# A change to a kernel

A Trainium2 kernel in Tile for eight cores. Each change is traced through the code before it is run; then its result is given, and at the end why.

## The inputs

From the reference program:

~~~python
kernel_name = 'mk_xattn_ffn_d1_seqx_r2_aa3513'
~~~

The reference program's inputs, by name, type and shape, before any split over the cores:

~~~text
x: bfloat16 [8, 512, 512]
ctx_1024: bfloat16 [8, 77, 512]
L0_xattn_Wq: bfloat16 [512, 512]
L0_xattn_bq: bfloat16 [512]
L0_xattn_Wk: bfloat16 [512, 512]
L0_xattn_bk: bfloat16 [512]
L0_xattn_Wv: bfloat16 [512, 512]
L0_xattn_bv: bfloat16 [512]
L0_xattn_Wo: bfloat16 [512, 512]
L0_xattn_bo: bfloat16 [512]
L0_ffn_ln1_weight: bfloat16 [512]
L0_ffn_ln1_bias: bfloat16 [512]
L0_ffn_ln2_weight: bfloat16 [512]
L0_ffn_ln2_bias: bfloat16 [512]
L0_ffn_qkv_weight: bfloat16 [768, 512]
L0_ffn_proj_weight: bfloat16 [512, 512]
L0_ffn_router_weight: bfloat16 [512, 8]
L0_ffn_moe_w1: bfloat16 [8, 512, 1024]
L0_ffn_moe_w2: bfloat16 [8, 1024, 512]
~~~

## The kernel

This version passes the check below. Parts that the changes do not touch are left out, as marked.

~~~python
import math
import concourse.bass as bass
from concourse import mybir
from concourse.masks import make_identity
from concourse.replica_groups import get_dma_mask_from_physical, logical_to_physical_core_id
AF = mybir.ActivationFunctionType
OP = mybir.AluOpType
F32 = mybir.dt.float32
BF = mybir.dt.bfloat16
F16 = mybir.dt.float16
I32 = mybir.dt.int32
U32 = mybir.dt.uint32
ET = mybir.EngineType
AX = mybir.AxisListType
GROUP = [list(range(8))]
EPS = 1e-5
CAP = 1280.0
NEG = -1.0e30
SCALE = 1.0 / (32.0 ** 0.5)
HALF = 256
RLO, RHI = 1.0e-33, 1.0e25
def input_shard_spec():
    return {}
def kernel(tc, ins, outs):
    nc = tc.nc
    out = outs[0]
    V, S, G, PE = nc.vector, nc.scalar, nc.gpsimd, nc.tensor
# ... lines 28 to 201 left out
    with (
        tc.sbuf_pool(name="const", bufs=1) as cp,
        tc.sbuf_pool(name="wts", bufs=1) as wp,
        tc.sbuf_pool(name="keep", bufs=1) as kp,
        tc.psum_pool(name="ps", bufs=1) as pp,
    ):
        nbank = [0]
        def bank(dtype=F32, n=512, i=None):
            if i is None:
                nbank[0] = (nbank[0] + 1) % 8
                i = nbank[0]
            return pp.tile([128, n], dtype, name=f"b{i}")
        ident = cp.tile([128, 128], BF, name="ident")
        make_identity(nc, ident[:])
        ones = cp.tile([128, 128], BF, name="ones")
        V.memset(ones[:], 1.0)
        tri = cp.tile([128, 128], BF, name="tri")
        V.memset(tri[:], 1.0)
        mhalf = cp.tile([128, 4], F32, name="mhalf")
        V.memset(mhalf[:], -0.5)
        mall = cp.tile([77, 8, 3, 4], BF, name="mall")
        V.memset(mall[:], 1.0)
        fall = cp.tile([128, 8, 8], F32, name="fall")
        V.memset(fall[:], 1.0)
        rows = kp.tile([24, 128], BF, name="rows")
        xt = kp.tile([128, 4, 512], BF, name="xt")
        resid = kp.tile([128, 4, 512], F32, name="resid")
        x1 = kp.tile([128, 4, 512], F32, name="x1")
        hid = kp.tile([128, 4, 512], F32, name="hid")
        mvc = kp.tile([128, 4, 2], F32, name="mvc")
        rc = kp.tile([128, 4], F32, name="rc")
        rwl = kp.tile([128, 4, 8], BF, name="rwl")
        rwb = kp.tile([128, 8], F32, name="rwb")
        euler = kp.tile([128, 4, 1], F32, name="euler")
        V.memset(euler[:], math.e)
        z = kp.tile([128, 4, 512], BF, name="z")
        vecs = kp.tile([128, 24], F32, name="vecs")
        rw = kp.tile([128, 4, 8], BF, name="rw")
        lg = kp.tile([128, 4, 8], F32, name="lg")
        m8 = kp.tile([128, 4, 8], F32, name="m8")
        ix8 = kp.tile([128, 4, 8], U32, name="ix8")
        flag = kp.tile([1, 1], I32, name="flag")
        fcnt = kp.tile([128, 1], BF, name="fcnt")
        fall8 = kp.tile([128, 1], BF, name="fall8")
        def warm(n, i):
            b = bank(i=i)
            for _ in range(n):
                PE.matmul(b[:], ident[:], ones[:].unsqueeze(1).to_broadcast([128, 4, 128]), start=True, stop=True)
        with tc.sbuf_pool(name="A", bufs=1) as ap_, tc.manual_schedule(engines={ET.PE, ET.DVE, ET.Activation, ET.Pool, ET.SP}):
            a1_cm = tc.sbuf_pool(name="A1", bufs=1)
            a1 = a1_cm.__enter__()
            ctx = a1.tile([77, 512], BF, name="ctx")
            wk = a1.tile([128, 4, 512], BF, name="wA")
            wv = ap_.tile([128, 4, 512], BF, name="wB")
            wq = a1.tile([128, 4, 512], BF, name="wq")
            bvb = ap_.tile([128, 512], BF, name="bvb")
            bob = ap_.tile([128, 512], BF, name="bob")
            qkvr = a1.tile([128, 6, 512], BF, name="qkvr")
            def wview(n):
                return ins[n].rearrange("(k p) d -> p k d", p=128)
# ... lines 262 to 267 left out
            nc.sync.dma_start(wk[:], wview("L0_xattn_Wk"))
            nc.sync.dma_start(ctx[:], ins["ctx_1024"][bass.ds(pid, 1), :, :].rearrange("a k d -> (a k) d"))
            nc.sync.dma_start(xt[:], x_rows[:, bass.ds(pid * 4, 4), :])
            nc.sync.dma_start(wv[:], wview("L0_xattn_Wv"))
            nc.sync.dma_start(wq[:], wview("L0_xattn_Wq"))
            for g in range(4):
                nc.sync.dma_start(qkvr[32 * g : 32 * g + 32, :, :], qv[g])
            KW = 4 * 77
            kva = a1.tile([128, 8, KW + 528], BF, name="kva")
            cc_cm = tc.collective(replica_groups=GROUP, shared_outs=[kva[:]], sems=1)
            cc = cc_cm.__enter__()
            kvm = a1.tile([128, KW + 528], BF, name="kvm")
# ... lines 280 to 283 left out
            maskX = cp.tile([77, 12], BF, name="maskX")
            pid_p = G.partition_id()
            G.tensor_copy(maskX[:], mall[:, bass.ds(pid_p, 1), :, :].rearrange("p a b c -> p (a b c)"))
            pi = cp.tile([128, 1], I32, name="pi")
            G.iota(pi[:], pattern=[[0, 1]], base=0, channel_multiplier=1)
            cs = a1.tile([128, 8, 16], F32, name="cs")
            G.iota(cs[:], pattern=[[1, 8], [0, 16]], base=16, channel_multiplier=0, allow_small_or_imprecise_dtypes=True)
            cil = a1.tile([128, 8, 16], F32, name="cil")
            G.iota(cil[:], pattern=[[0, 8], [1, 16]], base=0, channel_multiplier=0, allow_small_or_imprecise_dtypes=True)
            brow = ap_.tile([128, 768], BF, name="brow")
# ... lines 294 to 299 left out
            ctxT = a1.tile([128, 4, 77], BF, name="ctxT")
            b = bank(BF, 1024, i=1)
            for k in range(4):
                PE.transpose(b[:, k * 128 : k * 128 + 77], ctx[:, k * 128 : k * 128 + 128], ident[0:77, 0:77])
            S.copy(ctxT[:], b[:, 0:512].rearrange("p (k c) -> p k c", k=4)[:, :, 0:77])
            b = bank(i=2)
            for m in range(4):
                for k in range(4):
                    PE.matmul(b[:, m * 77 : m * 77 + 77], wk[:, k, m * 128 : m * 128 + 128], ctxT[:, k, :], start=(k == 0), stop=(k == 3))
            mva = ap_.tile([128, 4, 2], F32, name="mva")
            ra = ap_.tile([128, 4], F32, name="ra")
            def xstats(t):
                st = ap_.tile([128, 6], F32, name=f"sta{t}")
                V.bn_stats(st[:], xt[:, t, :])
                V.bn_aggr(mva[:, t, :], st[:])
                if t == 3:
                    V.tensor_scalar(ra[:], mva[:, :, 1], EPS, None, op0=OP.add)
                    G.tensor_tensor(ra[:], ra[:], mhalf[:], op=OP.pow)
            def xnorm(t):
                xn = a1.tile([128, 512], BF, name=f"xn{t}")
                V.tensor_scalar(xn[:], xt[:, t, :], mva[:, t, 0:1], ra[:, t : t + 1], op0=OP.subtract, op1=OP.mult)
                return xn
# ... lines 322 to 339 left out
            wo = ap_.tile([128, 4, 512], BF, name="wB")
            prr = a1.tile([128, 4, 512], BF, name="wA")
# ... lines 342 to 345 left out
            def fetch(e):
                a = w1s[e] = wp.tile([128, 4, 1024], BF, name=f"w1{e % 6}")
                nc.sync.dma_start(a[:], ins["L0_ffn_moe_w1"][e].rearrange("(k p) f -> p k f", p=128))
                c = w2s[e] = wp.tile([128, 8, 512], BF, name=f"w2{e % 6}")
                nc.sync.dma_start(c[:], ins["L0_ffn_moe_w2"][e].rearrange("(k p) f -> p k f", p=128))
            for e in range(6):
                fetch(e)
            xnT = a1.tile([128, 4, 128, 4], BF, name="xnT")
            for t in range(4):
                xn = xn0 if t == 0 else xnorm(t)
                b = bank(BF, 1024, i=4 + t)
                for k in range(4):
                    PE.transpose(b[:, k * 128 : k * 128 + 128], xn[:, k * 128 : k * 128 + 128], ident[:])
                S.copy(xnT[:, :, :, t], b[:, 0:512].rearrange("p (k c) -> p k c", k=4))
            QT = a1.tile([128, 4, 512], BF, name="QT")
            WT = ap_.tile([128, 4, 6, 128], BF, name="WT")
            WTu = a1.tile([128, 4, 6, 128], BF, name="WTu")
            l1bc = ap_.tile([128, 4], BF, name="l1bc")
# ... lines 364 to 367 left out
            iota1 = cp.tile([128, HALF], F16, name="iota1")
            G.iota(iota1[:], pattern=[[1, HALF]], base=1, channel_multiplier=0, allow_small_or_imprecise_dtypes=True)
            iota512 = cp.tile([128, 512], F16, name="iota512")
            G.iota(iota512[:], pattern=[[1, 512]], base=0, channel_multiplier=0, allow_small_or_imprecise_dtypes=True)
            iota8 = cp.tile([128, 8], F32, name="iota8")
            G.iota(iota8[:], pattern=[[1, 8]], base=0, channel_multiplier=0, allow_small_or_imprecise_dtypes=True)
            G.affine_select(fall[:], fall[:], pattern=[[1, 8], [-1, 8]], compare_op=OP.is_gt, fill=0.0, base=0, channel_multiplier=0)
            less = cp.tile([128, 8], F32, name="less")
            G.tensor_copy(less[:], fall[:, bass.ds(pid_p, 1), :].rearrange("p a b -> p (a b)"))
            pf = cp.tile([128, 1], F32, name="pf")
            maskL = ap_.tile([128, 128], BF, name="maskL")
            maskR = ap_.tile([128, 128], BF, name="maskR")
            def masks():
                pr = cp.tile([128, 1], I32, name="pr")
                V.tensor_scalar(pr[:], pi[:], 31, None, op0=OP.bitwise_and)
                prf = cp.tile([128, 2], F32, name="prf")
# ... lines 384 to 386 left out
                lt = a1.tile([128, 128], F32, name="lt")
# ... lines 388 to 395 left out
            aoT = ap_.tile([128, 4, 512], BF, name="aoT")
            rall = ap_.tile([128, 8, 16], F32, name="rall")
            PT = ap_.tile([128, 4, 512], BF, name="PT")
            env = {}
            def copy(eng, o, i):
                (S.copy if eng == "S" else V.tensor_copy)(o, i)
            def scaled(eng, o, i, w):
                if eng == "S":
                    S.activation(o, i, AF.Copy, scale=w)
                else:
                    V.tensor_scalar(o, i, w, None, op0=OP.mult)
            def keep_warm(b, n):
                for _ in range(n):
                    PE.matmul(b, ident[:], ones[:].unsqueeze(1).to_broadcast([128, 4, 128]), start=True, stop=True)
            def transposes(o, src, n=4):
                for k in range(n):
                    PE.transpose(o[:, k * 128 : k * 128 + 128], src(k), ident[:])
# ... lines 413 to 426 left out
            def f32banks(key, bs, w):
                env[key] = [bank(i=i) for i in bs]
                keep_warm(env[key][0][:], w)
                return env[key]
            def bfbank(key, bs, w):
                env[key] = bank(BF, 1024, i=bs[0])
                if w:
                    keep_warm(env[key][:].bitcast(F32), w)
                return env[key]
            def ptile(sp):
                if ("p", sp) not in env:
                    env["p", sp] = (a1.tile([128, 6, 512], BF, name="qkvr") if sp % 2 else a1.tile([128, 4, 512], BF, name="wq"))[0:77, 0:4, :]
                return env["p", sp]
            def x_step(op, ix, eng, bs, w):
                m = int(ix) if ix else 0
                if op == "q":
                    (b,) = f32banks(("q", m), bs, w)
                    for k in range(4):
                        PE.matmul(b[:], wq[:, k, m * 128 : m * 128 + 128], xnT[:, k, :, :].rearrange("p c t -> p (c t)"), start=(k == 0), stop=(k == 3))
                elif op == "qe":
                    b = env["q", m][0]
                    if eng == "V":
                        V.tensor_scalar(QT[:, m, :], b[:], bq[:, m : m + 1], None, op0=OP.add)
                    else:
                        S.activation(QT[:, m, :], b[:], AF.Identity, bias=bq[:, m : m + 1])
                elif op == "wt":
                    transposes(bfbank(("wt", m), bs, w), lambda c: qkvr[:, c, m * 128 : m * 128 + 128], 6)
                elif op == "wu":
                    copy(eng, WTu[:, m, :, :].rearrange("p c d -> p (c d)"), env["wt", m][:, 0:768])
                elif op == "ws":
                    scaled(eng, WT[:, m, :, :].rearrange("p c d -> p (c d)"), env["wt", m][:, 0:768], l1w[:, m : m + 1])
# ... lines 458 to 491 left out
                elif op == "xn":
                    env["ao", m] = a1.tile([128, 512], BF, name=f"xn{m}")
# ... lines 494 to 496 left out
                elif op == "xv":
                    copy(eng, aoT[:, :, m * 128 : m * 128 + 128], env["xt", m][:, 0:512].rearrange("p (m c) -> p m c", m=4))
                elif op == "pt":
                    transposes(bfbank(("pt", m), bs, w), lambda o: prr[:, o, m * 128 : m * 128 + 128])
                elif op == "pe":
                    copy(eng, PT[:, m, :], env["pt", m][:, 0:512])
                elif op == "bi" and m < 3:
                    (b,) = f32banks(("bi", m), bs, w)
                    c0, n = [(0, 4), (4, 2)][m - 1]
                    for k in range(4):
                        PE.matmul(b[0:1, 0 : n * 128], l1bc[:, k : k + 1], WTu[:, k, c0 : c0 + n, :].rearrange("p c d -> p (c d)"), start=(k == 0), stop=(k == 3))
                elif op == "be" and m < 3:
                    c0, n = [(0, 4), (4, 2)][m - 1]
                    copy(eng, brow[0:1, c0 * 128 : (c0 + n) * 128], env["bi", m][0][0:1, 0 : n * 128])
                elif op == "rl":
                    env["l2bb"] = ap_.tile([128, 512], BF, name="bvb")
# ... lines 513 to 525 left out
            xTs = kp.tile([128, 4, 512], BF, name="xt")
            h1 = hid
            mvb = ap_.tile([128, 4, 2], F32, name="mvb")
            rb = ap_.tile([128, 4, 2], F32, name="rb")
            nmr = ap_.tile([128, 4], F32, name="nmr")
            VS = a2.tile([128, 4, 4, 33], BF, name="VS")
            V.memset(VS[:, :, :, 32:33], 1.0)
            def p_step(op, ix, eng, bs, w):
                t = int(ix or 0)
                if op == "b2":
                    env["back2"] = [bank(i=i) for i in bs]
                    for b in env["back2"]:
                        keep_warm(b[:], w)
                elif op == "gt":
                    gelu = kp.tile([128, 1], F32, name="gelu")
                    S.activation(gelu[:], mhalf[:, 0:1], AF.Gelu_apprx_tanh)
                elif op == "wo":
                    (b,) = f32banks(("wo", t), bs, w)
                    for k in range(4):
                        PE.matmul(b[:], aoT[:, k, bass.ds(t, 128, step=4)], wo[:, k, :], start=(k == 0), stop=(k == 3))
                elif op == "wp":
                    V.tensor_tensor(x1[:, t, :], env["wo", t][0][:], x1[:, t, :], op=OP.add)
                    st = ap_.tile([128, 6], F32, name=f"stb{t}")
                    V.bn_stats(st[:], x1[:, t, :])
                    V.bn_aggr(mvb[:, t, :], st[:])
                    V.tensor_scalar(rb[:, t, 0:1], mvb[:, t, 1:2], EPS, None, op0=OP.add)
                    V.tensor_scalar(rb[:, t, 1:2], mvb[:, t, 1:2], 1.0 + EPS, EPS * EPS, op0=OP.mult, op1=OP.add)
                elif op == "pw":
                    G.tensor_tensor(rb[:, t, :], rb[:, t, :], mhalf[:, 0:2], op=OP.pow)
                elif op == "ln":
                    env["ln", t] = a2.tile([128, 512], BF, name=f"ln1{t}")
# ... lines 557 to 559 left out
                elif op == "hid":
                    if eng == "S":
                        S.activation(hid[:, t, :], x1[:, t, :], AF.Identity, scale=rb[:, t, 0:1], bias=nmr[:, t : t + 1])
                    else:
                        G.tensor_scalar(hid[:, t, :], x1[:, t, :], mvb[:, t, 0:1], rb[:, t, 0:1], op0=OP.subtract, op1=OP.mult)
                elif op == "lt":
                    transposes(bfbank(("lt", t), bs, w), lambda k: env["ln", t][:, k * 128 : k * 128 + 128])
                elif op == "le":
                    env["lnT", t] = a2.tile([128, 4, 128], BF, name=f"lnT{t}")
                    copy(eng, env["lnT", t][:].rearrange("p k c -> p (k c)"), env["lt", t][:, 0:512])
                elif op == "qa":
                    (b,) = f32banks(("qa", t), bs, w)
# ... lines 572 to 583 left out
                elif op == "ka":
                    copy(eng, qkT[:, t, 0:4, :].rearrange("p c d -> p (c d)"), env["qa", t][0][:])
                elif op == "kb":
                    copy(eng, qkT[:, t, 4, :], env["qb", t][0][:, 0:128])
                    copy(eng, VS[:, t, :, 0:32], env["qb", t][0][:, 128:256].rearrange("p (g d) -> p g d", g=4))
                elif op == "sc":
                    b4 = f32banks(("sc", t), bs, w)
# ... lines 591 to 594 left out
                elif op == "ex":
                    env["pu", t] = a2.tile([128, 4, 512], BF, name=f"pu{t}")
# ... lines 597 to 608 left out
                elif op == "nm":
                    env["so", t] = a2.tile([128, 512], BF, name=f"ap{t}")
                    normalise(env["av", t], 4 + t, env["so", t], 1)
                elif op == "no":
                    env["so", t] = a2.tile([128, 512], BF, name=f"ap{t}")
# ... lines 614 to 616 left out
                elif op == "ae":
                    env["ao2", t] = a2.tile([128, 4, 128], BF, name=f"ao2{t}")
                    copy(eng, env["ao2", t][:].rearrange("p k c -> p (k c)"), env["at", t][:, 0:512])
                elif op == "pj":
                    (b,) = f32banks(("pj", t), bs, w)
                    for m in range(4):
                        PE.matmul(b[:], env["ao2", t][:, m, :], PT[:, m, :], start=(m == 0), stop=(m == 3))
                elif op == "hp":
                    p_step("ha", ix, eng, bs, w)
                    p_step("hs", ix, eng, bs, w)
                elif op == "ha":
                    V.tensor_tensor(h1[:, t, :], env["pj", t][0][:], hid[:, t, :], op=OP.add)
                elif op == "hs":
                    st = kp.tile([128, 6], F32, name=f"stc{t}")
                    V.bn_stats(st[:], h1[:, t, :])
                    V.bn_aggr(mvc[:, t, :], st[:])
                    V.tensor_scalar(rc[:, t : t + 1], mvc[:, t, 1:2], EPS, None, op0=OP.add)
                elif op == "fa":
# ... lines 635 to 646 left out
                elif op == "ze":
                    env["xT", t] = xTs[:, t, :].rearrange("p (k c) -> p k c", k=4)
                    copy(eng, xTs[:, t, :], env["zt", t][:, 0:512])
                elif op == "lm":
                    if ("lm", t // 2) not in env:
# ... lines 652 to 665 left out
            qkT = a2.tile([128, 4, 5, 128], BF, name="qkT")
            fin_ = a2.tile([128, 128], BF, name="fin_")
# ... lines 668 to 671 left out
        def exact():
            with tc.sbuf_pool(name="F", bufs=1) as fp:
                def load_w(n, src):
                    w = fp.tile([128, 4, 512], BF, name=n)
                    nc.sync.dma_start(w[:], wview(src))
                    return w
                def soft(sc, p, h, k, scale, out_):
                    mx = fp.tile([128, 16], F32, name="mx")
                    V.tensor_reduce(mx[0:p, 0:h], sc, axis=AX.X, op=OP.max)
                    V.tensor_tensor(sc, sc, mx[0:p, 0:h].unsqueeze(2).to_broadcast([p, h, k]), op=OP.subtract)
                    S.activation(sc, sc, AF.Exp, scale=scale)
                    V.tensor_reduce(mx[0:p, 0:h], sc, axis=AX.X, op=OP.add)
                    V.reciprocal(mx[0:p, 0:h], mx[0:p, 0:h])
                    V.tensor_tensor(out_, sc, mx[0:p, 0:h].unsqueeze(2).to_broadcast([p, h, k]), op=OP.mult)
                def norm(o, i):
                    st = fp.tile([128, 6], F32, name="fst")
                    mv = fp.tile([128, 2], F32, name="fmv")
                    r = fp.tile([128, 1], F32, name="fr")
                    V.bn_stats(st[:], i)
                    V.bn_aggr(mv[:], st[:])
                    V.tensor_scalar(r[:], mv[:, 1:2], EPS, None, op0=OP.add)
                    G.tensor_tensor(r[:], r[:], mhalf[:, 0:1], op=OP.pow)
                    V.tensor_scalar(o, i, mv[:, 0:1], r[:], op0=OP.subtract, op1=OP.mult)
                def flip(src, n=4, p=128, w=128):
                    b = bank(BF, 1024)
                    for k in range(n):
                        PE.transpose(b[0:w, k * 128 : k * 128 + p], src(k), ident[0:p, 0:p])
                    return b[0:w, 0 : n * 128].rearrange("q (k c) -> q k c", k=n)[:, :, 0:p]
                xt = kp.tile([128, 4, 512], BF, name="xt")
                nc.sync.dma_start(xt[:], x_rows[:, bass.ds(pid * 4, 4), :])
                fwq, fwk = load_w("fwq", "L0_xattn_Wq"), load_w("fwk", "L0_xattn_Wk")
                fwv, fwo = load_w("fwv", "L0_xattn_Wv"), load_w("fwo", "L0_xattn_Wo")
                fpr = load_w("fpr", "L0_ffn_proj_weight")
                fqr = fp.tile([128, 6, 512], BF, name="fqr")
                for g in range(4):
                    nc.sync.dma_start(fqr[32 * g : 32 * g + 32, :, :], qv[g])
                fbv, fbo = fp.tile([128, 512], BF, name="fbv"), fp.tile([128, 512], BF, name="fbo")
                nc.sync.dma_start(fbv[:], ins["L0_xattn_bv"][:].partition_broadcast(128))
                nc.sync.dma_start(fbo[:], ins["L0_xattn_bo"][:].partition_broadcast(128))
                lp = fp.tile([64, 4], F32, name="lp")
                tq = fp.tile([64, 1], I32, name="tq")
# ... lines 713 to 718 left out
                mA = fp.tile([64, 77], F32, name="mA")
                V.tensor_scalar(mA[:], iota512[0:64, 0:77], lp[:, 1:2], NEG, op0=OP.is_gt, op1=OP.mult)
                mi = fp.tile([128, 128], I32, name="mi")
                G.iota(mi[:], pattern=[[1, 128]], base=1024, channel_multiplier=-1)
                V.tensor_scalar(mi[:], mi[:], 15, None, op0=OP.bitwise_and)
                mB = fp.tile([128, 128], F32, name="mB")
# ... lines 725 to 727 left out
                fx = fp.tile([128, 4, 128, 4], BF, name="fx")
                for t in range(4):
                    xn = fp.tile([128, 512], BF, name="fxn")
                    norm(xn[:], xt[:, t, :])
                    S.copy(fx[:, :, :, t], flip(lambda k: xn[:, k * 128 : k * 128 + 128]))
                fq = fp.tile([128, 4, 512], BF, name="fq")
                for m in range(4):
# ... lines 735 to 738 left out
                fao = fp.tile([128, 4, 512], BF, name="fx")
                fsc = fp.tile([128, 16, 128], F32, name="fsc")
                fP = fp.tile([128, 16, 128], BF, name="fP")
                fPT = fp.tile([128, 16, 128], BF, name="fPT")
                for s in range(8):
                    cx = fp.tile([77, 512], BF, name="fcx")
                    nc.sync.dma_start(cx[:], ins["ctx_1024"][s])
                    cT = fp.tile([128, 4, 77], BF, name="fcT")
                    S.copy(cT[:], flip(lambda k: cx[:, k * 128 : k * 128 + 128], p=77))
                    kT, vv = fp.tile([128, 4, 77], BF, name="fkT"), fp.tile([77, 512], BF, name="fvv")
                    b = bank()
# ... lines 750 to 763 left out
                    for h8 in range(2):
                        S.copy(fPT[0:77, 8 * h8 : 8 * h8 + 8, 0:64], flip(lambda k: fP[0:64, 8 * h8 + k, 0:77], n=8, p=64, w=77))
                    b = bank()
                    for h in range(16):
                        PE.matmul(b[0:64, 32 * h : 32 * h + 32], fPT[0:77, h, 0:64], vv[:, 32 * h : 32 * h + 32], start=True, stop=True)
                    ao = fp.tile([64, 512], BF, name="fa")
                    V.tensor_copy(ao[:], b[0:64, :])
                    S.copy(fao[:, :, s * 64 : s * 64 + 64], flip(lambda k: ao[:, k * 128 : k * 128 + 128], p=64))
                fx1 = kp.tile([128, 4, 512], F32, name="x1")
                fh = kp.tile([128, 4, 512], F32, name="hid")
                for t in range(4):
                    b = bank()
                    for k in range(4):
                        PE.matmul(b[:], fao[:, k, bass.ds(t, 128, step=4)], fwo[:, k, :], start=(k == 0), stop=(k == 3))
                    V.tensor_tensor(fx1[:, t, :], b[:], fbo[:], op=OP.add)
                    V.tensor_tensor(fx1[:, t, :], fx1[:, t, :], xt[:, t, :], op=OP.add)
                    norm(fh[:, t, :], fx1[:, t, :])
                fWT, fPR = fp.tile([128, 4, 6, 128], BF, name="fWT"), fp.tile([128, 4, 512], BF, name="fwq")
                for k in range(4):
                    S.copy(fWT[:, k, :, :], flip(lambda c: fqr[:, c, k * 128 : k * 128 + 128], n=6))
                    S.copy(fPR[:, k, :].rearrange("p (o c) -> p o c", o=4), flip(lambda o: fpr[:, o, k * 128 : k * 128 + 128]))
                for t in range(4):
                    ln = fp.tile([128, 512], BF, name="fxn")
                    norm(ln[:], fh[:, t, :])
                    lT = fp.tile([128, 4, 128], BF, name="flT")
# ... lines 789 to 791 left out
                    qk = fp.tile([128, 5, 128], BF, name="fqk")
# ... lines 793 to 797 left out
                    vs = fp.tile([128, 128], BF, name="fvs")
# ... lines 799 to 808 left out
                    for h8 in range(2):
                        S.copy(fPT[:, 8 * h8 : 8 * h8 + 8, :], flip(lambda k: fP[:, 8 * h8 + k, :], n=8))
                    b = bank()
                    for h in range(16):
                        PE.matmul(b[:, 32 * h : 32 * h + 32], fPT[:, h, :], vs[:, 32 * (h // 4) : 32 * (h // 4) + 32], start=True, stop=True)
                    so_ = fp.tile([128, 512], BF, name="fso")
                    V.tensor_copy(so_[:], b[:])
                    sT = fp.tile([128, 4, 128], BF, name="flT")
                    S.copy(sT[:], flip(lambda k: so_[:, k * 128 : k * 128 + 128]))
                    b = bank()
                    for k in range(4):
# ... lines 820 to 823 left out
                    xT = fp.tile([128, 4, 128], BF, name="fxT")
# ... lines 825 to 833 left out
        def route_and_mix(direct):
            order = tc.manual_schedule(engines={ET.PE, ET.DVE, ET.Activation})
            order.__enter__()
            oh = kp.tile([128, 8, 8], F32, name="oh")
            lo = kp.tile([128, 8, 8], F32, name="lo")
            M = kp.tile([128, 4, 8], BF, name="M")
            oh4 = oh[:].rearrange("p (t i) e -> p t i e", i=2)
            Ms = kp.tile([128, 4, 8], BF, name="Ms")
            Ls = kp.tile([128, 2, 8], BF, name="Ls")
            dd = kp.tile([128, 4, 1], F32, name="dd")
            ee = kp.tile([128, 4, 1], F32, name="ee")
            R = kp.tile([128, 4, 8], F32, name="R")
            R4 = R[:].rearrange("p (a u) e -> p a u e", u=2)
            Re = kp.tile([128, 4, 8], F32, name="Re")
            cnt = [kp.tile([1, 8], I32, name=f"cnt{hf}") for hf in range(2)]
            pos = [kp.tile([1, 8], I32, name=f"pos{hf}") for hf in range(2)]
            off = kp.tile([128, 2, 8], F32, name="off")
            if not direct:
                p_step("b2", "", "P", [5, 6], 1)
            back2 = env["back2"]
            def late(*todo):
                if direct:
                    for step in todo:
                        p_step(*step)
            iob = iota8[:].unsqueeze(1).unsqueeze(1).to_broadcast([128, 2, 2, 8])
            def ixb(hf):
                return ix8[:, 2 * hf : 2 * hf + 2, 0:2].unsqueeze(3).to_broadcast([128, 2, 2, 8])
            def top2(hf):
                ts = slice(2 * hf, 2 * hf + 2)
                V.tensor_tensor(oh4[:, ts, :, :], iob, ixb(hf), op=OP.is_equal)
                V.tensor_tensor(M[:, ts, :], oh4[:, ts, 0, :], oh4[:, ts, 1, :], op=OP.add)
            def ranks(hf):
# ... lines 866 to 871 left out
                V.tensor_tensor(R[:, 2 * hf + 1, :], b[:, 0:8], m0, op=OP.add)
                V.tensor_scalar(cnt[hf][:], b[0:1, 8:16], 1.0, float(HALF), op0=OP.max, op1=OP.min)
                if hf == 0:
                    onehot(0, [0])
# ... lines 876 to 881 left out
            def before(hf):
                q = slice(4 * hf, 4 * hf + 4)
                lo4 = lo[:, q, :].rearrange("p (t i) e -> p t i e", i=2)
                V.tensor_tensor(lo4, iob, ixb(hf), op=(OP.is_gt, OP.is_lt)[hf])
                with nc.allow_low_precision("small whole numbers"):
                    V.tensor_reduce(Ls[:, hf, :], lo[:, q, :].rearrange("p w e -> p e w"), axis=AX.X, op=OP.add)
            def before_done(hf):
                b = bank(i=0)
                PE.matmul(b[:, 0:8], ones[:], Ls[:, hf, :], start=True, stop=True)
                env["before", hf] = b
            def offsets(hf):
                b = env["before", hf]
                V.tensor_copy(pos[hf][:], b[0:1, 0:8])
                V.tensor_copy(off[:, hf, :], b[:, 0:8])
            allc = kp.tile([128, 8, 16], BF, name="allc")
            def exchange():
                V.tensor_tensor(Ms[:, 2, :], Ms[:, 0, :], Ms[:, 1, :], op=OP.add)
                V.tensor_copy(Ms[:, 3, :], fcnt[:].to_broadcast([128, 8]))
                V.tensor_tensor(dd[:], m8[:, :, 1:2], m8[:, :, 0:1], op=OP.subtract)
                with tc.collective(replica_groups=GROUP, shared_outs=[allc[:]], sems=1) as cc:
                    (recv,) = cc.sems
                    inc = cc.remote_dma_broadcast_einops(allc[:], Ms[:, 2:4, :].rearrange("p a e -> p (a e)"), remote_sem=recv, repeat="R p e -> S p R e")
                    cc.wait_inc(recv, inc, acquire=[allc[:]])
                G.tensor_tensor(ee[:], euler[:], dd[:], op=OP.pow)
            TW = kp.tile([128, 4, 2, 2], BF, name="TW")
            sl = kp.tile([128, 4, 2], F32, name="sl")
            gw = kp.tile([128, 4, 2], F32, name="gw")
            pre = kp.tile([128, 4, 8], F32, name="pre")
            lsum = kp.tile([128, 8], F32, name="lsum")
            so = kp.tile([128, 4, 2, 8], F32, name="so")
            fsum = kp.tile([128, 1], F32, name="fsum")
            totb = kp.tile([128, 8], BF, name="totb")
            lessc = kp.tile([128, 8, 8], F32, name="lessc")
            def totals():
                with nc.allow_low_precision("small whole numbers"):
                    V.tensor_reduce(totb[:], allc[:, :, 0:8].rearrange("p r e -> p e r"), axis=AX.X, op=OP.add)
                V.tensor_tensor(lessc[:], allc[:, :, 0:8], less[:].unsqueeze(2).to_broadcast([128, 8, 8]), op=OP.mult)
                V.tensor_reduce(lsum[:], lessc[:].rearrange("p r e -> p e r"), axis=AX.X, op=OP.add)
                V.tensor_reduce(fsum[:], allc[:, :, 8], axis=AX.X, op=OP.add)
                V.tensor_scalar(fall8[:], fsum[:], 1023.5, None, op0=OP.is_lt)
            def gates(part):
                if part == 0:
                    V.tensor_tensor(R4, R4, off[:].unsqueeze(2).to_broadcast([128, 2, 2, 8]), op=OP.add)
                    V.tensor_tensor(so[:], oh4, R[:].unsqueeze(2).to_broadcast([128, 4, 2, 8]), op=OP.mult)
                    V.tensor_reduce(sl[:], so[:], axis=AX.X, op=OP.add)
# ... lines 927 to 939 left out
                else:
# ... lines 941 to 943 left out
                    V.tensor_tensor(so[:], oh4, pre[:].unsqueeze(2).to_broadcast([128, 4, 2, 8]), op=OP.mult)
                    ok = kp.tile([128, 4, 2], F32, name="ok")
                    V.tensor_reduce(ok[:], so[:], axis=AX.X, op=OP.add)
                    V.tensor_scalar(ok[:], ok[:], CAP, None, op0=OP.is_lt)
                    V.tensor_tensor(TW[:, :, :, 1], gw[:], ok[:], op=OP.mult)
            with tc.sbuf_pool(name="B", bufs=1) as bp:
                every = bp.tile([128, 8, 4, 512], BF, name="every")
                out_rows = out.rearrange("s (q r) d -> (s q) r d", r=32).rearrange("p (c t) d -> p c t d", t=4)
                skip = "the counts were clamped when they were stored"
                steps = [(0, e) for e in range(8)] + [(1, e) for e in range(7, -1, -1)]
                N = len(steps)
                st = [{} for _ in steps]
                W_ = 3 * HALF
                Y, SB, Wm, STs = [], [], [], []
                for i in range(2):
                    Wm.append(bp.tile([128, 4, HALF], BF, name=f"Wm{i}"))
                Y.append(bp.tile([128, 4, W_], BF, name="Y0"))
                STs.append(bp.tile([128, 8, 2, HALF], BF, name="ST0"))
                def reuse():
                    a, c = (kp.tile([128, 4, 512], F32, name=n)[:].rearrange("p t d -> p (t d)").bitcast(BF) for n in ("x1", "hid"))
                    Y.append(a[:, 0 : 4 * W_].rearrange("p (a c) -> p a c", a=4))
                    STs.append(c.rearrange("p (e u c) -> p e u c", e=8, u=2))
                    return kp.tile([128, 4, 512], BF, name="xt")
                def load(eng, cv, lo, hi):
                    _, v = nc.values_load_multi_w_load_instructions(cv, engines=[eng], min_val=lo, max_val=hi, skip_runtime_bounds_check_because=skip)
                    return v
                def sel(hf, e0, e1):
                    q = range(8 * hf + e0, 8 * hf + e1)
                    cv = cnt[hf][0:1, e0:e1]
                    for eng, et in ((PE, ET.PE), (V, ET.DVE), (S, ET.Activation)):
                        c = load(et, cv, 1, HALF)
                        for k in range(0, len(q), 4):
                            eng.move_shape([eng.shape_register(r) for r in q[k : k + 4]], [[(1, v), (HALF, 2)] if eng is S else [(1, v)] for v in c[k : k + 4]])
                        if eng is S and q.start == 0:
                            eng.move_shape([S.shape_register(16)], [[(1, c[0])]])
                    for n, (h, e) in enumerate(steps):
                        if h == hf and e0 <= e < e1:
                            k = 8 * hf + e
                            st[n].update(rp=PE.shape_register(k), rv=V.shape_register(k), rs=S.shape_register(k), rk=S.shape_register(16), e=e, hf=hf)
                            st[n]["ST"] = STs[hf][:, e, :, :]
                def place(hf):
                    for n, v in zip(range(8 * hf, 8 * hf + 8), load(ET.Activation, pos[hf][0:1, :], 0, 512)[:: 1 - 2 * hf]):
                        st[n]["off"] = v
                    if hf == 1:
                        for n, v in zip((N - 1, N - 2), load(ET.DVE, pos[1][0:1, 0:2], 0, 512)):
                            st[n]["offv"] = v
                def onehot(n, us=(0, 1)):
                    hf, e = steps[n]
                    for u in us:
                        V.tensor_scalar(STs[hf][:, e, u, :], iota1[:], Re[:, 2 * hf + u, e : e + 1], None, op0=OP.is_equal)
                def dispatch(n, kk, eng="V"):
                    d = st[n]
                    if kk == 0:
                        d["X"] = bp.tile([128, 4, HALF], BF, name=f"xe{n % 2}")
                    b = bank(i=(2, 7)[kk])
                    for k2 in range(2):
                        k = 2 * kk + k2
                        for u in range(2):
                            PE.matmul(
                                b[:, k2 * HALF : k2 * HALF + HALF].shape_from_register(d["rp"]), z[:, 2 * d["hf"] + u, k * 128 : k * 128 + 128],
                                d["ST"][:, u, :].shape_from_register(d["rp"]), start=(u == 0), stop=(u == 1),
                            )
                    for k2 in range(2):
                        k = 2 * kk + k2
                        if eng == "S":
                            S.activation(
                                d["X"][:, k, :].shape_from_register(d["rk"]), b[:, k2 * HALF : k2 * HALF + HALF].shape_from_register(d["rk"]),
                                AF.Identity, scale=l2w[:, k : k + 1], bias=l2b[:, k : k + 1],
                            )
                            continue
                        V.tensor_scalar(
                            d["X"][:, k, :].shape_from_register(d["rv"]), b[:, k2 * HALF : k2 * HALF + HALF].shape_from_register(d["rv"]),
                            l2w[:, k : k + 1], l2b[:, k : k + 1], op0=OP.mult, op1=OP.add,
                        )
                def fc1(n, ff):
                    d = st[n]
                    if ff == 0:
                        d["H"] = bp.tile([128, 8, HALF], BF, name=f"hT{n % 2}")
                    b = bank(i=3 + ff % 2)
                    for f2 in range(2):
                        f = 2 * ff + f2
                        for k in range(4):
                            PE.matmul(
                                b[:, f2 * HALF : f2 * HALF + HALF].shape_from_register(d["rp"]), w1s[d["e"]][:, k, f * 128 : f * 128 + 128],
                                d["X"][:, k, :].shape_from_register(d["rp"]), start=(k == 0), stop=(k == 3),
                            )
                    S.activation(
                        d["H"][:, 2 * ff : 2 * ff + 2, :].rearrange("p a b -> p (a b)").shape_from_register(d["rs"]),
                        b[:].shape_from_register(d["rs"]), AF.Gelu_apprx_tanh,
                    )
                def fc2(n, hh):
                    d = st[n]
                    b = back2[hh]
                    def keep(eng, off, a, c):
                        copy(eng, Y[d["hf"]][:, 2 * hh + a : 2 * hh + c, bass.ds(off, HALF)], b[:, a * HALF : c * HALF].rearrange("p (a c) -> p a c", a=c - a))
                    for h2 in range(2):
                        h = 2 * hh + h2
                        for f in range(8):
                            PE.matmul(
                                b[:, h2 * HALF : h2 * HALF + HALF].shape_from_register(d["rp"]), w2s[d["e"]][:, f, h * 128 : h * 128 + 128],
                                d["H"][:, f, :].shape_from_register(d["rp"]), start=(f == 0), stop=(f == 7),
                            )
                    if n >= N - 2 and hh == 1:
                        keep("V", d["offv"], 0, 1)
                        keep("S", d["off"], 1, 2)
                    else:
                        keep("S", d["off"], 0, 2)
                def packed(hf, u):
                    if u == 0:
                        SB.append(bp.tile([128, 2, 2, 512], BF, name="SB"))
                    for i in range(2):
                        V.tensor_scalar(SB[hf][:, u, i, :], iota512[:], sl[:, 2 * hf + u, i : i + 1], None, op0=OP.is_equal)
                def weigh(hf):
                    b = bank(i=0)
                    for blk in range(4):
                        for m in range(4):
                            u, i = divmod(m, 2)
                            PE.matmul(b[:, 2 * blk : 2 * blk + 2], SB[hf][:, u, i, blk * 128 : blk * 128 + 128], TW[:, 2 * hf + u, i, :], start=(m == 0), stop=(m == 3))
                    tk = bp.tile([128, 4, 2], F32, name=f"tk{hf}")
                    V.tensor_copy(tk[:], b[:, 0:8].rearrange("p (a c) -> p a c", c=2))
                    for blk in range(4):
                        G.tensor_scalar(Wm[hf][:, blk, :], iota512[:, 0:HALF], tk[:, blk, 0:1], tk[:, blk, 1:2], op0=OP.is_equal, op1=OP.mult)
                def turn(hf, blk, i, hs=range(4)):
                    if 0 in hs:
                        env["t", hf, blk] = bank(BF, 1024, i=i)
                    for h in hs:
                        PE.transpose(env["t", hf, blk][:, h * 128 : h * 128 + 128], Y[hf][:, h, blk * 128 : blk * 128 + 128], ident[:])
                def back(hf, blk, eng):
                    y = env["y", hf, blk] = env["ys"][:, blk, :]
                    copy(eng, y, env["t", hf, blk][:, 0:512])
                acc = {}
                def combine(hf, todo, last=False):
                    for u, blk in todo:
                        if blk == 0:
                            acc[u] = bank(i=u)
                        y = env["y", hf, blk]
                        PE.matmul(acc[u][:], Wm[hf][:, blk, u * 128 : u * 128 + 128], y, start=(blk == 0), stop=(blk == 3))
                    if last:
                        ts = (2 * hf, 2 * hf + 1)
                        with tc.collective(replica_groups=GROUP, shared_outs=[every[:, :, t, :] for t in ts], sems=4 if direct else 2, alternate_barrier_sems=direct) as cc:
                            fins = []
                            for u, t in enumerate(ts):
                                fin = bp.tile([128, 512], BF, name=f"fin{u}")
                                V.tensor_tensor(fin[:], acc[u][:], resid[:, t, :], op=OP.add)
                                fins.append(fin)
                            if direct:
                                to_first(cc, ts, fins)
                            else:
                                for u, t in enumerate(ts):
                                    inc = cc.remote_dma_broadcast_einops(every[:, :, t, :], fins[u][:], remote_sem=cc.sems[u], repeat="R p f -> S p R f")
                                    cc.wait_inc(cc.sems[u], inc, acquire=[every[:, :, t, :]])
                        if direct:
                            with tc.If(pid == 0):
                                for t in ts:
                                    for g in (slice(0, 4), slice(4, 8)):
                                        nc.sync.dma_start(out_rows[:, g, t, :], every[:, g, t, :])
                        else:
                            for t in ts:
                                nc.sync.dma_start(out_rows[:, :, t, :], every[:, :, t, :])
                def to_first(cc, ts, fins):
                    for arm in tc.SwitchCoreId([ET.Pool], n=128):
                        r = arm.logical % 8
                        chip = [logical_to_physical_core_id(arm.logical - r + k) for k in range(8)]
                        masks = [get_dma_mask_from_physical(p, chip[0]) for p in chip]
                        for u, t in enumerate(ts):
                            cc.remote_dma(
                                every[:, r, t, :], fins[u][:], remote_sem=cc.sems[2 * u + r // 4], pid=chip[0] % 8, routing_id=arm.pa.rid, dma_engine_mask=masks[r],
                            )
                        if r == 0:
                            for u, t in enumerate(ts):
                                for g in range(2):
                                    cc.wait_inc(cc.sems[2 * u + g], sum(bin(m).count("1") for m in masks[4 * g : 4 * g + 4]), acquire=[every[:, 4 * g : 4 * g + 4, t, :]])
                if True:
                    top2(0)
                    ranks(0)
                    sel(0, 0, 2)
                    dispatch(0, 0)
                    dispatch(0, 1, "S")
                    before(0)
                    dispatch(1, 0)
                    for n in range(N + 1):
                        nxt, one, two = n + 1 < N, n < N, 1 <= n
                        if nxt and n:
                            dispatch(n + 1, 0)
                        if one:
                            fc1(n, 0)
                            fc1(n, 1)
                        if nxt:
                            dispatch(n + 1, 1)
                        if n == 0:
                            sel(0, 2, 8)
                            before_done(0)
                        if n == 6:
                            env["ys"] = reuse()
                            sel(1, 0, 8)
                        if two:
                            fc2(n - 1, 0)
                        if n + 2 < N:
                            onehot(n + 2)
                        if n == 0:
                            offsets(0)
                            late(("hs", "3", "V", [], 0), ("pz", "3", "G", [], 0))
                        if n == 1:
                            late(("hp", "2", "V", [], 0), ("pz", "2", "G", [], 0), ("rs", "3", "G", [], 0), ("rs", "2", "G", [], 0))
                        if n == 2:
                            late(("z", "3", "V", [], 0), ("z", "2", "V", [], 0))
                        if n == 3:
                            late(("zt", "3", "P", [0], 0), ("ze", "3", "S", [], 0), ("zt", "2", "P", [1], 0), ("ze", "2", "S", [], 0))
                        if n == 4:
                            late(("lm", "2", "P", [0], 0), ("lm", "3", "P", [0], 0), ("lg", "1", "V", [], 0))
                            top2(1)
                        if n == 5:
                            ranks(1)
                            exchange()
                            before(1)
                        if n == 6:
                            before_done(1)
                            offsets(1)
                            gates(0)
                        if n == 7:
                            totals()
                        if n == 8:
                            gates(3)
                        if n in (9, 10):
                            turn(0, 2 * n - 18, 2)
                            back(0, 2 * n - 18, "V")
                        if one:
                            fc1(n, 2)
                            fc1(n, 3)
                        if two:
                            fc2(n - 1, 1)
                        if n in (9, 10):
                            turn(0, 2 * n - 17, 7)
                            back(0, 2 * n - 17, "V")
                        if n in (11, 12):
                            combine(0, [(u, blk) for blk in (2 * n - 22, 2 * n - 21) for u in range(2)], n == 12)
                        if n == 0:
                            place(0)
                        if n in (6, 7):
                            gates(n - 5)
                            packed(0, n - 6)
                        if n == 7:
                            place(1)
                        if n in (10, 11):
                            packed(1, n - 10)
                        if n in (9, 13):
                            weigh(n // 13)
                        e = {1: 6, 2: 7, 9: 1, 10: 0}.get(n)
                        if e is not None:
                            fetch(e)
                    for hs in ((0, 1), (2, 3)):
                        for blk in range(4):
                            turn(1, blk, (7, 2, 3, 4)[blk], hs)
                            if 3 in hs:
                                back(1, blk, "VSVV"[blk])
                    combine(1, [(u, blk) for u in range(2) for blk in range(4)], True)
            order.__exit__(None, None, None)
        route_and_mix(True)
        lost = nc.values_load(flag[0:1, 0:1], min_val=0, max_val=128)
        with tc.If(lost > 0):
            exact()
            for e in range(6):
                fetch(e)
            route_and_mix(False)
~~~

## The check

Each version is built for the chip and then run in the instruction-level simulator with its race detector on. The run must end, and the outputs must be finite and agree with the reference within bounds. A version can fail by a data race, a semaphore race, a deadlock, NaN or inf, wrong values, a read of memory that it has not written, or a refusal by the build. The simulator fills memory that was never written with NaN and refuses most reads of bytes that still belong to an earlier tile. Tile gives a tile its slot at its first write; tiles of one tag take their slots in the order in which the code first writes them, while other ready work may be reordered; a deadlock over slots is found when the kernel is built.

## Change 1, to the kernel above

~~~diff
--- before.py
+++ after.py
@@ -984,9 +984,6 @@
                 def place(hf):
                     for n, v in zip(range(8 * hf, 8 * hf + 8), load(ET.Activation, pos[hf][0:1, :], 0, 512)[:: 1 - 2 * hf]):
                         st[n]["off"] = v
-                    if hf == 1:
-                        for n, v in zip((N - 1, N - 2), load(ET.DVE, pos[1][0:1, 0:2], 0, 512)):
-                            st[n]["offv"] = v
                 def onehot(n, us=(0, 1)):
                     hf, e = steps[n]
                     for u in us:
@@ -1033,9 +1030,7 @@
                     )
                 def fc2(n, hh):
                     d = st[n]
-                    b = back2[hh]
-                    def keep(eng, off, a, c):
-                        copy(eng, Y[d["hf"]][:, 2 * hh + a : 2 * hh + c, bass.ds(off, HALF)], b[:, a * HALF : c * HALF].rearrange("p (a c) -> p a c", a=c - a))
+                    b = env["last"] if n == N - 1 and hh else back2[hh]
                     for h2 in range(2):
                         h = 2 * hh + h2
                         for f in range(8):
@@ -1043,11 +1038,7 @@
                                 b[:, h2 * HALF : h2 * HALF + HALF].shape_from_register(d["rp"]), w2s[d["e"]][:, f, h * 128 : h * 128 + 128],
                                 d["H"][:, f, :].shape_from_register(d["rp"]), start=(f == 0), stop=(f == 7),
                             )
-                    if n >= N - 2 and hh == 1:
-                        keep("V", d["offv"], 0, 1)
-                        keep("S", d["off"], 1, 2)
-                    else:
-                        keep("S", d["off"], 0, 2)
+                    S.copy(Y[d["hf"]][:, 2 * hh : 2 * hh + 2, bass.ds(d["off"], HALF)], b[:].rearrange("p (a c) -> p a c", a=2))
                 def packed(hf, u):
                     if u == 0:
                         SB.append(bp.tile([128, 2, 2, 512], BF, name="SB"))
@@ -1133,6 +1124,9 @@
                         if n == 0:
                             sel(0, 2, 8)
                             before_done(0)
+                        if n == N - 1:
+                            env["last"] = bank(i=7)
+                            V.memset(env["last"][:], 0.0)
                         if n == 6:
                             env["ys"] = reuse()
                             sel(1, 0, 8)
@@ -1193,7 +1187,7 @@
                             fetch(e)
                     for hs in ((0, 1), (2, 3)):
                         for blk in range(4):
-                            turn(1, blk, (7, 2, 3, 4)[blk], hs)
+                            turn(1, blk, (6, 2, 3, 4)[blk], hs)
                             if 3 in hs:
                                 back(1, blk, "VSVV"[blk])
                     combine(1, [(u, blk) for u in range(2) for blk in range(4)], True)
~~~

### Trace

1. The hunks, in order.
 - `place`: for `hf == 1` the loop that loads `pos[1][0:1, 0:2]` on the vector engine into `st[n]["offv"]` goes.
 - `fc2` head: `b` becomes `env["last"] if n == N - 1 and hh else back2[hh]`, and the helper `keep` goes.
 - `fc2` tail: the split copy of steps 14 and 15 becomes one `S.copy` of both 256-column halves at `d["off"]`.
 - Main loop: at `n == N - 1` a new tile of tag `b7` is taken and `V.memset` writes zero to it.
 - Tail: `turn(1, 0, ...)` moves from bank 7 to bank 6.

2. Removed offsets: does anything still need `offv`? Its only printed readers were the `keep("V", d["offv"], 0, 1)` lines, removed too. `d["off"]` comes from `load(ET.Activation, pos[hf][0:1, :], 0, 512)[:: 1 - 2 * hf]`. For `hf = 1` the step is -1, so st[8] gets pos[1][7] and st[15] gets pos[1][0]. All eight are set at loop trip 7 by `place(1)`, and the first `fc2` of the second half is `fc2(8, 0)` at trip 9. The register was loaded on the engine that issues `S.copy`, so the operand is on the right engine. Closed.

3. Which trip uses which bank in `fc2`? N is 16 and the loop runs n = 0 to 16.
 - Trip 1: `fc2(0, 0)` and `fc2(0, 1)`; 0 is not 15, so `back2[0]` and `back2[1]`.
 - Trip 9: `fc2(8, ·)`, both from `back2`.
 - Trip 15: `fc2(14, ·)`, still `back2`; `env["last"]` is created in this trip.
 - Trip 16: `fc2(15, 0)` takes `back2[0]`, and `fc2(15, 1)` takes `env["last"]`.
 The name is therefore set one trip before its only use. On the second call, `route_and_mix(False)`, trip 15 sets it anew, so no stale handle is carried.

4. Who writes all the bytes that `S.copy(... b[:] ...)` reads? The matmuls write `b[:, h2 * HALF : h2 * HALF + HALF].shape_from_register(d["rp"])`, so only `cnt` columns of each 256. With cnt = 60, columns 0 to 59 and 256 to 315 are written; 60 to 255 and 316 to 511 are not. For `back2` the `b2` step runs `keep_warm(b[:], w)`, whose matmul fills 4 x 128 = 512 columns when w is at least 1; the non-direct call passes w = 1. For the new tile, `V.memset(env["last"][:], 0.0)` covers all 512 fp32 columns on 128 partitions. The unwritten columns thus read 0, which is finite. That line closes the question.

5. Is a vector memset there legal, and does it disturb accumulation? The tile is F32 by the default of `bank`, a 4-byte write to PSUM, which the Trainium skill's PSUM page allows to VectorE. The same page says such writes do not change the `has_written` bits, and that `first_mm` clears bits and not data over the bank. `start=(f == 0)` heads each group, so f = 0 overwrites the zeros and f = 1 to 7 accumulate. The group for h2 = 1 begins only after that for h2 = 0 has issued f = 7, so clearing the bits then breaks no open sum, and its data stay. Closed.

6. Slot of tag `b7`, one buffer: who holds it at trip 15? Users by trip: `dispatch(n + 1, 1)` for n up to 14; `turn(0, ·, 7)` at trips 9 and 10. At trip 14 `dispatch(15, 1)` writes bank 7, and its two `V.tensor_scalar` calls read it, since `eng` defaults to "V". At trip 15 `nxt` is false (16 < 16), so no dispatch takes bank 7 again. The memset is the first write of the new tile and stands in the vector order after those two reads. All accessors of the earlier tile precede it in code, so the release cannot depend on anything later: no cycle. The matmuls of `fc2(15, 1)` depend on the memset through the same tile, a vector write before a tensor write that Tile orders, so the bank is not touched by two engines at once.

7. After trip 15, is `b7` asked for while "last" is live? The printed users at trips 15 and 16 are banks 3 and 4 in `fc1(15, ·)`, and `back2`. The tail turns now use 6, 2, 3, 4, and `combine(1, ...)` uses 0 and 1. None is 7. Had the first turn stayed on 7, its first transpose would have waited for the copy of `fc2(15, 1)`; the move avoids that.

8. Bank 6 in the tail: is the old tile `back2[1]` finished? Its last access is `fc2(14, 1)` at trip 15: matmuls, then `S.copy`. No code after touches `back2[1]` in this call. `turn(1, 0, 6, (0, 1))` takes a BF 1024 tile of tag `b6`, also 2 KiB, whose first write is a transpose issued after `fc2(15, 1)`. It waits for a copy that lies earlier on the scalar queue, so no cycle. The direct call's `b2` banks are in a left-out schedule; were the pair reversed, bank 6 would be `back2[0]`, last read by the copy of `fc2(15, 0)`, still before the turn. Either way it closes.
 Does a later `back2` use exist? The non-direct call runs `p_step("b2", "", "P", [5, 6], 1)` first and rebinds it.

9. Reads of the turned tile: the first pass writes h = 0, 1 (columns 0 to 255), the second h = 2, 3; `back` runs only with 3 in `hs` and reads columns 0 to 511. All are written, in one tile held by `env["t", 1, 0]`, since `if 0 in hs` creates it once. Banks 3 and 4 carry blocks 2 and 3 as before.

10. Are the values in Y still right? Each copy writes 256 columns from its offset, and the surplus is overwritten by the next expert, whose offset is larger: for `hf = 1`, `is_lt` counts tokens of higher experts, and the steps run e = 7 down to 0. All writes now come from the scalar engine in code order, and they overlap in `Y[1]`, so Tile tracks their order; the vector/scalar split is gone. Step 15's surplus is harmless: with 512 entries in a half, its offset plus its true count is 512, and `turn` reads columns 0 to 511 only. The largest end is 512 + 256 = 768 = `W_`, within the tile. The source view `"p (a c) -> p a c"` with a = 2 is [128, 2, 256], as is the destination.

11. Neighbours on the queues: on the vector engine the memset follows the `dispatch(15, 1)` work and precedes the tail `back` copies, with no value passed to them. The removed vector copies wrote `Y[1]`, and the transposes now wait on scalar writes instead, which Tile derives. No semaphore is written by hand in any hunk.

12. Weighing: no fault was found. The riskiest new access is the full-bank scalar read of `env["last"]`, closed by `V.memset(env["last"][:], 0.0)`; next is reuse of bank 6, closed by `back2[1]` having its last access in `fc2(14, 1)`. What remains open is only left-out lines that might name `offv` or bank 7. The forecast is a pass.

Verdict before the run: it passes the check (chance of passing: 92 in 100).

### Result

The version passed the check.

## Why change 1 passed

A near version read memory that it had not written, or went out of bounds:

~~~text
concourse.bass_interp.WorkerFailure: Worker process crashed during simulation: 1 (exit code 1), 2 (exit code 1), 3 (exit code 1), 4 (exit code 1), 5 (exit code 1), 6 (exit code 1), 7 (exit code 1), 8 (exit code 1)
Worker 1 raised RuntimeError: Attempt to read data for psum tensor b7_3596 (id: 219) accessed memory that's potentially conflicting with
- b7_1198 (line 213, id: 92)
- b7_2031 (line 213, id: 147)
- b7_2756 (line 213, 
~~~

From that version to this one:

~~~diff
--- before.py
+++ after.py
@@ -1031,5 +1031,5 @@
                 def fc2(n, hh):
                     d = st[n]
-                    b = bank(i=7) if n == N - 1 and hh else back2[hh]
+                    b = env["last"] if n == N - 1 and hh else back2[hh]
                     for h2 in range(2):
                         h = 2 * hh + h2
@@ -1125,4 +1125,7 @@
                             sel(0, 2, 8)
                             before_done(0)
+                        if n == N - 1:
+                            env["last"] = bank(i=7)
+                            V.memset(env["last"][:], 0.0)
                         if n == 6:
                             env["ys"] = reuse()
~~~

Where it could most easily break: `fc2(15, 1)` takes a fresh bank-7 tile. Its matmuls write `b[:, h2 * HALF : h2 * HALF + HALF].shape_from_register(d["rp"])`, only as many columns of each 256 as the expert's count, while the new `S.copy` reads all of `b[:]`, 512 columns. `back2` is filled by `keep_warm` in its `b2` step (w = 1 in the printed call); a fresh tile is not.

The near version took `bank(i=7)` inside `fc2` with no fill. Its message fits: a read of `b7_3596` "potentially conflicting with" the older `b7_1198`, `b7_2031` and `b7_2756`. The message does not name the reading instruction, but the lines that differ change only this tile, and that copy is its only reader. The rule, from the check's text and the message, is that most reads of bytes still belonging to an earlier tile are refused.

`V.memset(env["last"][:], 0.0)` makes all 512 columns the new tile's own. The tile is F32, so the write is legal; the PSUM page says VectorE writes leave the `has_written` bits alone, and `start=(f == 0)` opens each sum by overwriting. The last earlier `b7` reads are the `V.tensor_scalar` calls of `dispatch(15, 1)` in trip 14, ahead of the memset. No later printed user in the same call takes bank 7, because the first tail turn moved to bank 6, where `back2[1]` (banks [5, 6] in the printed `b2` call) ended with `fc2(14, 1)`.

On a chip. No chip run of this version is shown, and a pass in the simulator leaves that open.

The trace in hindsight. The forecast was right. Step 4 decided it: count-limited matmul writes against a 512-column read, closed by the memset.

Step 10 is false in one phrase: the next expert's "offset is larger". An expert with no tokens in the half leaves the next offset equal; it is never smaller. The surplus is still overwritten, since each copy writes 256 columns from its offset.

Steps 4 and 8 rested on the left-out direct `b2` schedule, its warm count and banks; the run met no fault there. The pass also settles, for the simulator, the doubt of step 12 that a left-out line might need `offv` or bank 7.

To carry over. When an accumulator moves from a bank filled once to a fresh tile, compare the columns its register-shaped matmuls write with the columns the copy reads, and find the line that fills the rest in the new tile.
